# A change to a kernel

A Trainium2 kernel in raw Bass. Each change is traced through the code before it is run; then its result is given, and at the end why.

## The inputs

From the reference program:

~~~python
kernel_name = 'mk_decoder_postln_d1_seqx_r4_445c36'
~~~

The reference program's inputs, by name, type and shape:

~~~text
x: float32 [4, 512, 512]
ctx_1024: float32 [4, 512, 256]
L0_attn_log_decay: float32 [16]
L0_attn_Wq: float32 [512, 512]
L0_attn_Wk: float32 [512, 512]
L0_attn_Wv: float32 [512, 512]
L0_attn_Wo: float32 [512, 512]
L0_attn_Wg1: float32 [512, 32]
L0_attn_Wg2: float32 [32, 512]
L0_attn_norm_w: float32 [512]
L0_xattn_Wq: float32 [128, 256]
L0_xattn_bq: float32 [128]
L0_xattn_Wk: float32 [128, 256]
L0_xattn_bk: float32 [128]
L0_ffn_gate_w: float32 [512, 1536]
L0_ffn_up_w: float32 [512, 1536]
L0_ffn_down_w: float32 [1536, 512]
L0_ffn_gate_scale: float32 [1536]
L0_ffn_up_scale: float32 [1536]
L0_ffn_down_scale: float32 [512]
~~~

## The kernel

This version passes the check below. Parts that the changes do not touch are left out, as marked.

~~~python
from contextlib import ExitStack
import concourse.bass as bass
from concourse import mybir
F32 = mybir.dt.float32
F32R = mybir.dt.float32r
F16 = mybir.dt.float16
BF16 = mybir.dt.bfloat16
U32 = mybir.dt.uint32
I32 = mybir.dt.int32
ALU = mybir.AluOpType
ACT = mybir.ActivationFunctionType
AX_X = mybir.AxisListType.X
P = 128
B, N, D = 4, 512, 512
H, HD = 16, 32
C = N // P
K = D // P
G = K
J = P // HD
CTX = 256
KC = CTX // P
FF = 1536
FT = FF // P
# ... lines 24 to 32 left out
def f32v(ap):
    return ap.bitcast(F32)
def build(nc, x, ctx_in, ld, wq, wk, wv, wo, wg1, wg2, nw, xwq, xbq, xwk, xbk,
# ... lines 36 to 43 left out
    with ExitStack() as top:
        def sem(name):
            return top.enter_context(nc.semaphore(name))
        def sb(name, shape, dt=F32, stack=top):
            return stack.enter_context(nc.sbuf_tensor(name, shape, dt))
        bank = [top.enter_context(nc.psum_tensor(f"bank{i}", [P, 512], F32)) for i in range(8)]
        ident = sb("ident", [P, P])
        wgu = sb("wgu", [P, 2, K, FF], F16)
# ... lines 52 to 57 left out
        with ExitStack() as ph:
            def s1(name, shape, dt=F32):
                return sb(name, shape, dt, ph)
# ... lines 61 to 64 left out
            xt_hi = s1("xt_hi", [P, K, N], F32R)
            xt_lo = s1("xt_lo", [P, K, N], F32R)
            qt_hi = s1("qt_hi", [P, N], F32R)
            qt_lo = s1("qt_lo", [P, N], F32R)
            kt_hi = s1("kt_hi", [P, N], F32R)
            kt_lo = s1("kt_lo", [P, N], F32R)
            v = s1("v", [P, C, D])
            probs = s1("probs", [P, C, J, P])
            qf = s1("qf", [P, N])
            kf = s1("kf", [P, N])
# ... lines 75 to 81 stand in the diff
            state = s1("state", [P, C - 1, HD])
            decay = s1("decay", [P, G, J, P])
            qdec = s1("qdec", [P, G, P])
            kdec_t = s1("kdec_t", [P, H])
            head_rows = s1("head_rows", [P, J])
            ramp_p = s1("ramp_p", [P, 1])
# ... lines 88 to 101 stand in the diff
            mv = s1("mv", [P, C, 2])
            var_e = s1("var_e", [P, C])
            rstd = s1("rstd", [P, C])
            ldb = s1("ldb", [P, H])
            ldp = s1("ldp", [P, G])
            nw_p = s1("nw_p", [P, K])
            wq_raw = wdn[:, 4:12, :].rearrange("p f d -> p (f d)").bitcast(F32).rearrange("p (k d) -> p k d", k=K)
# ... lines 109 to 115 stand in the diff
            diff = osq[:, 1, :]
            ramp_i = qd[:, 0, 0, :].bitcast(I32)
            ramp = qd[:, 0, 1, :]
            wv_loaded, wo_loaded = sem("wv_loaded"), sem("wo_loaded")
            FIRST, REST = slice(0, P), slice(P, D)
# ... lines 121 to 137 left out
            b5_ps, b5_done, g1h_done = sem("b5_ps"), sem("b5_done"), sem("g1h_done")
            qhi_done, q_split, khi_done, k_split = sem("qhi_done"), sem("q_split"), sem("khi_done"), sem("k_split")
            qd_ready = sem("qd_ready")
            sc_ps, probs_done, pv_done, og_done = sem("sc_ps"), sem("probs_done"), sem("pv_done"), sem("og_done")
            state_step, sq_ready, ss_ps, ss_done = sem("state_step"), sem("sq_ready"), sem("ss_ps"), sem("ss_done")
            rs_ready, rs_wide_done, bc_ps, bc_done = sem("rs_ready"), sem("rs_wide_done"), sem("bc_ps"), sem("bc_done")
            oth_done, ot_done, wo_ps, y_done = sem("oth_done"), sem("ot_done"), sem("wo_ps"), sem("y_done")
# ... lines 145 to 159 left out
            SC_BANK = (2, 3, 6, 7)
# ... lines 161 to 163 left out
            def b5_use(name, g):
                return B5_ORDER.index((name, g))
# ... lines 166 to 169 left out
            def b5_read(b, n):
                return 1 + B5_USES * b + n + 1
            def heads(b, nb):
# ... lines 173 to 213 stand in the diff
                        ("q", 0, 0), ("k", 0, 0), ("q_split", 0, 0), ("setup", 0, 4), ("k_split", 0, 0),
                        ("v", 0, 0), ("v", 0, 1), ("setup", 0, 5), ("q_decay", 0, 0), ("v", 0, 2), ("prep", 0, 0),
                        ("v", 0, 3), ("k_turned", 0, 0), ("g1", 0), ("wo", 0), ("tables", 0)]
            def last_batch():
                b, g = B - 1, G - 1
                st = heads(b, None)
                weights = st.index(("k", b, g)) + 1
# ... lines 221 to 235 stand in the diff
                    stage(*st)
                with eng.Fori(0, B - 1) as i:
                    for st in heads(i, i + 1) + outputs_and_values(i, i + 1):
                        stage(*st)
                for st in last_batch():
                    if st[0] == "X":
# ... lines 242 to 262 left out
        with ExitStack() as ph:
# ... lines 264 to 301 left out
            xp_ps, xp_done, xhi_done, exp_done = sem("xp_ps"), sem("xp_done"), sem("xhi_done"), sem("exp_done")
# ... lines 303 to 311 left out
            def share(first, end, quarter):
                return [first + (end - first) * (quarter + i) // 4 for i in range(2)]
            def sq_piece(n):
                i, f4, k = n // (3 * K), n // K % 3, n % K
                dst = (fu_hi, fu_lo)[n // FT][:, n % FT, :].bitcast(BF16)
                return dst, wgu[:, i, k, f4 * 512:(f4 + 1) * 512]
            CT, QK, AT, XM, X2T = 0, KC, KC + 10, KC + 14, KC + 18
            def en_use(m):
                return KC + 2 + 4 * (m // 2) + m % 2
            def x1t_use(t):
# ... lines 322 to 329 stand in the diff
                return XP_USES * b + n + 1
            def xp_read(b, n):
                return 2 + XP_USES * b + n + 1
            def xhi(b, n):
                return len(HIGHS) * b + HIGHS.index(n) + 1
            X_STAGES = [[], [("ctx",)], [("qk",)], [("en", 0, 1)], [("x1t", 0, 1)], [("en", 2, 3)], [("x1t", 2, 3)],
                        [("at", 0, 1)], [("at", 2, 3)], [("xm", 0)], [("xm", 1)], [("xm", 2), ("xm", 3)],
                        [("x2t", 0, 1)], [("x2t", 2, 3)], [], []]
# ... lines 338 to 364 left out
            def sync_phase2(sp):
                def first_loads():
                    sp.wait_ge(pa_ps, pa_result(B - 1, pa_use("v", C - 1)))
# ... lines 368 to 374 left out
                def later_loads():
                    sp.wait_ge(pa_ps, PA_USES * (B + 1))
# ... lines 377 to 448 left out
            def scalar_phase2(act):
# ... lines 450 to 454 left out
                def x_stage(b, st):
# ... lines 456 to 490 left out
                    elif st[0] == "x2t":
                        for t in st[1:]:
                            high(b, X2T + t, x2t_hi[:, :, t * P:(t + 1) * P], blocks(b, X2T + t), func=ACT.Copy,
                                 scale=X2_SCALE)
                def fuse_high(i, f):
                    act.wait_ge(gu_done, 2 + i * FT + f + 1)
                    nc.scalar.activation(fu_hi[:, f, :], fu[:, f % 2, :], ACT.Copy).then_inc(fhi_done, 1)
# ... lines 498 to 510 left out
            def tensor_phase2(pe):
                def column_norms():
                    pe.wait_ge(const2, 3)
                    pe.wait_ge(og_done, 1 + B * G)
                    for n in range(SQ):
# ... lines 516 to 522 left out
                        for f in range(4):
                            col = (k * 2 + i) * FT + f4 * 4 + f
                            mm = nc.tensor.matmul(bank[4][:, col:col + 1], sq_piece(n)[0][:, f * P:(f + 1) * P],
                                                  ones[:], start=True, stop=True)
                    mm.then_inc(norms_done, 1)
                def three(out_, a_hi, a_lo, b_hi, b_lo, ks):
                    for k in ks:
                        for q, (a, bb) in enumerate(((a_hi, b_hi), (a_hi, b_lo), (a_lo, b_hi))):
# ... lines 531 to 538 stand in the diff
                def x_stage(b, st):
                    if st[0] == "weights":
                        pe.wait_ge(xw_loaded, 32)
                        pe.wait_ge(qkv_done, qkv_read(B - 1, pa_use("q", G - 1)))
                        for i in range(2):
                            for k in range(KC):
                                mm = nc.tensor.transpose(bank[0][:, (i * KC + k) * P:(i * KC + k + 1) * P],
                                                         xw_raw[:, i, k * P:(k + 1) * P], ident[:])
                        mm.then_inc(xw_ps, 1)
                    elif st[0] == "norms":
                        column_norms()
                    elif st[0] == "ctx":
                        if isinstance(b, int):
                            pe.wait_ge(xw_done, 2)
                            pe.wait_ge(qkv_done, QKV_USES * B)
                        pe.wait_ge(cn_loaded, 16 * (b + 1))
                        for k in range(KC):
                            turn(b, CT + k, lambda t: cn[:, t, k * P:(k + 1) * P], range(C))
# ... lines 557 to 563 stand in the diff
                        for t in st[1:]:
                            pe.wait_ge(x1_loaded[t], 16 * (b + 1))
                            turn(b, x1t_use(t), lambda k: x1n[:, t, k * P:(k + 1) * P], range(K))
                    elif st[0] == "en":
# ... lines 568 to 574 stand in the diff
                    elif st[0] == "at":
                        for m in st[1:]:
                            pe.wait_ge(xp_done, xp_read(b, en_use(m)))
                            turn(b, AT + m, lambda k: att[:, m, k * P:(k + 1) * P], range(K))
                    elif st[0] == "xm":
# ... lines 580 to 586 stand in the diff
                    elif st[0] == "x2t":
                        for t in st[1:]:
                            pe.wait_ge(x2_ready, b * C + t + 1)
                            turn(b, X2T + t, lambda k: x2n[:, t, k * P:(k + 1) * P], range(K))
                def inner_tile(i, f):
                    if f == 0:
                        pe.wait_ge(xp_done, xp_read(i, X2T + C - 1))
                    pe.wait_ge(gu_done, i * FT + f + 1)
                    for w, (first_bank, ready) in enumerate(((0, g_ps), (2, u_ps))):
                        for k in range(K):
                            for q, xt in enumerate((x2t_hi, x2t_lo)):
                                mm = nc.tensor.matmul(bank[first_bank + f % 2][:], wgu[:, w, k, f * P:(f + 1) * P],
                                                      xt[:, k, :], start=(k + q == 0), stop=(k == K - 1 and q == 1))
                        mm.then_inc(ready, 1)
                def down_tile(i, t):
# ... lines 602 to 605 left out
                    for f in range(FT):
                        if t == 0 and f >= FT - 2:
                            pe.wait_ge(flo_done, 2 + i * FT + f + 1)
                        for q, fa in enumerate((fu_hi, fu_lo)):
                            mm = nc.tensor.matmul(bank[4 + t % 2][:], fa[:, f, t * P:(t + 1) * P], wdn[:, f, :],
                                                  start=(f + q == 0), stop=(f == FT - 1 and q == 1))
                    mm.then_inc(dn_ps, 1)
# ... lines 613 to 769 left out
        with nc.Block() as block:
# ... lines 771 to 834 left out
            def _(pool):
                def set_up(part):
# ... lines 837 to 849 left out
                    elif part == 3:
                        for k in range(K):
                            pool.wait_ge(wvo_hi_done, k + 1)
                            nc.gpsimd.tensor_tensor(w_lo["wv"][:, k, :], wv_raw[:, k, :], f32v(w_hi["wv"][:, k, :]),
                                                    ALU.subtract).then_inc(wlo_done, 1)
# ... lines 855 to 871 left out
                def stage(name, b, *a):
# ... lines 873 to 875 left out
                    if name == "wo":
                        for k in range(K):
                            pool.wait_ge(wvo_hi_done, K + k + 1)
                            nc.gpsimd.tensor_tensor(w_lo["wo"][:, k, :], wo_raw[:, k, :], f32v(w_hi["wo"][:, k, :]),
                                                    ALU.subtract).then_inc(wlo_done, 1)
                    elif name == "prep":
# ... lines 882 to 890 left out
                        nc.gpsimd.tensor_tensor(dst, piece, magic[:, r % 2, :], ALU.subtract).then_inc(prep_done, 1)
                    elif name == "q_decay":
                        g = a[0]
                        m = b * G + g
                        if g >= 2 or not isinstance(b, int):
                            pool.wait_ge(pv_done, 4 * (m - 1))
                        if isinstance(b, int) and g == 0:
                            pool.wait_ge(tables_done, 1)
                        pool.wait_ge(qkv_done, qkv_read(b, pa_use("q", g)))
                        nc.gpsimd.tensor_tensor(
                            qd[:, g % 2, :, :], qf[:, P:N].rearrange("p (c s) -> p c s", c=C - 1),
# ... lines 902 to 908 stand in the diff
                        n = b * C + c + 1
                        pool.wait_ge(mv_ready, n)
# ... lines 911 to 917 left out
            def _(act):
                def set_up(part):
# ... lines 920 to 926 left out
                    elif part == 3:
                        act.wait_ge(ramps_done, 3)
                        act.wait_ge(ldp_loaded, 16 * J)
                        nc.scalar.activation(kdec_t[:], ldb[:], ACT.Exp, scale=ramp_p[:, 0:1])
                        for g in range(G):
                            mm = nc.scalar.activation(qdec[:, g, :], ramp, ACT.Exp, scale=ldp[:, g:g + 1],
                                                      bias=ldp[:, g:g + 1])
                        mm.then_inc(tables_done, 1)
                def stage(name, b, *a):
# ... lines 936 to 951 left out
                    elif name == "x":
                        t = a[0]
                        act.wait_ge(pa_ps, pa_result(b, t))
                        nc.scalar.activation(xt_hi[:, :, t * P:(t + 1) * P],
                                             bank[x_bank(b, t)][:].rearrange("p (k c) -> p k c", k=K), ACT.Copy
                                             ).then_inc(xth_done, 1)
                    elif name in ("q", "k", "v"):
                        n = pa_use(name, a[0])
                        m = b * G + a[0]
                        dst = {"q": qf[:], "k": kf[:], "v": v[:, a[0], :]}[name]
                        act.wait_ge(pa_ps, pa_result(b, n))
# ... lines 963 to 968 stand in the diff
                    elif name == "q_split":
                        m = b * G + a[0]
                        act.wait_ge(qkv_done, qkv_read(b, pa_use("q", a[0])))
                        if a[0] > 0 or not isinstance(b, int):
                            act.wait_ge(sc_ps, m)
                        nc.scalar.activation(qt_hi[:], qf[:], ACT.Copy).then_inc(qhi_done, 1)
                    elif name == "k_split":
                        act.wait_ge(qkv_done, qkv_read(b, pa_use("k", a[0])))
                        nc.scalar.activation(kt_hi[:], kf[:], ACT.Copy).then_inc(khi_done, 1)
                    elif name == "g1":
                        act.wait_ge(b5_ps, b5_result(b, b5_use("g1", 0)))
                        nc.scalar.activation(g1_st[:], bank[5][:], ACT.Copy).then_inc(g1h_done, 1)
# ... lines 981 to 987 stand in the diff
                        if isinstance(b, int) and b == 0 and a[0] == 0:
                            act.wait_ge(tables_done, 1)
                        turned = bank[5][:, 0:(C - 1) * P].rearrange("p (c s) -> p c s", c=C - 1)
                        for j in range(J):
                            h = a[0] * J + j
                            r = slice(j * HD, (j + 1) * HD)
                            mm = nc.scalar.activation(kn[:, :, r], turned[:, :, r], ACT.Identity,
                                                      scale=kdec_t[:, h:h + 1])
# ... lines 996 to 1003 stand in the diff
                        n = b * G + g + 1
                        act.wait_ge(rs_ready, n)
                        act.wait_ge(bc_ps, n)
                        nc.scalar.activation(rs_wide[:].rearrange("p c (j e) -> p (c j) e", j=J),
# ... lines 1008 to 1019 stand in the diff
                pe.sem_inc(pa_ps, PA_USES)
                pe.sem_inc(wo_ps, 1)
# ... lines 1022 to 1031 stand in the diff
                        pe.wait_ge(b5_done, b5_read(b, b5_use("state", g)))
                    span = slice(c * P, (c + 1) * P)
                    for j in range(J):
                        cols = slice((g * J + j) * HD, (g * J + j + 1) * HD)
                        mm = nc.tensor.matmul(bank[4][j * HD:(j + 1) * HD, span], v[:, c, cols], probs[:, c, j, :],
                                              start=(c == 0), stop=(c == 0), skip_group_check=True)
                    if c >= 1:
                        for j in range(J):
                            r = slice(j * HD, (j + 1) * HD)
                            mm = nc.tensor.matmul(bank[4][r, span], state[r, c - 1, :], qd[r, g % 2, c - 1, :],
                                                  start=False, stop=True, skip_group_check=True)
                    mm.then_inc(pv_done, 1)
                def stage(name, b, *a):
                    first_batch = isinstance(b, int) and b == 0
                    if name == "x":
# ... lines 1047 to 1054 left out
                        for k in range(K):
                            mm = nc.tensor.transpose(bank[x_bank(b, t)][:, k * P:(k + 1) * P],
                                                     xy[:, t, k * P:(k + 1) * P], ident[:])
                        mm.then_inc(pa_ps, 1)
                    elif name in ("q", "k"):
# ... lines 1060 to 1071 left out
                        mm.then_inc(pa_ps, 1)
                    elif name == "v":
# ... lines 1074 to 1076 left out
                        for k in range(K):
                            if first_batch and t == 0:
                                pe.wait_ge(wlo_done, k + 1)
                            for i, (xt, wt) in enumerate(((xt_hi, w_hi), (xt_hi, w_lo), (xt_lo, w_hi))):
                                mm = nc.tensor.matmul(bank[n % 2][:], xt[:, k, t * P:(t + 1) * P], wt["wv"][:, k, :],
                                                      start=(k + i == 0), stop=(k == K - 1 and i == 2))
                        mm.then_inc(pa_ps, 1)
                    elif name == "g1":
                        if first_batch:
                            pe.wait_ge(wlo_done, K + 2)
                        pe.wait_ge(b5_done, b5_free(b, b5_use("g1", 0)))
                        for k in range(K):
                            for i, (wt, xt) in enumerate(((wg1_a, xt_hi), (wg1_b, xt_lo))):
                                mm = nc.tensor.matmul(bank[5][:], wt[:, k, :], xt[:, k, :],
                                                      start=(k + i == 0), stop=(k == K - 1 and i == 1))
                        mm.then_inc(b5_ps, 1)
                    elif name == "scores":
                        g = a[0]
                        m = b * G + g
                        pe.wait_ge(q_split, m + 1)
                        pe.wait_ge(k_split, m + 1)
                        pe.wait_ge(probs_done, 1 + J * m)
                        if g == 0:
                            pe.wait_ge(y_done, 1 + C * b)
                        for c in range(C):
                            ch = slice(c * P, (c + 1) * P)
                            for i, (kt, qt) in enumerate(((kt_hi, qt_hi), (kt_hi, qt_lo), (kt_lo, qt_hi))):
                                for j in range(J):
                                    r = slice(j * HD, (j + 1) * HD)
                                    mm = nc.tensor.matmul(bank[SC_BANK[j]][:, ch], kt[r, ch], qt[r, ch],
                                                          start=(i == 0), stop=(i == 2))
                        mm.then_inc(sc_ps, 1)
                    elif name == "values":
                        values(b, *a)
                    elif name == "k_turned":
                        g = a[0]
                        pe.wait_ge(qkv_done, qkv_read(b, pa_use("k", g)))
                        pe.wait_ge(b5_done, b5_free(b, b5_use("kn", g)))
                        for c in range(C - 1):
                            mm = nc.tensor.transpose(bank[5][:, c * P:(c + 1) * P], kf[:, c * P:(c + 1) * P], ident[:])
                        mm.then_inc(b5_ps, 1)
                    elif name == "state":
# ... lines 1119 to 1124 stand in the diff
                                cols = slice((g * J + j) * HD, (g * J + j + 1) * HD)
                                mm = nc.tensor.matmul(bank[5][j * HD:(j + 1) * HD, c * HD:(c + 1) * HD],
                                                      kn[:, c, j * HD:(j + 1) * HD], v[:, c, cols],
                                                      start=True, stop=True)
                        mm.then_inc(b5_ps, 1)
# ... lines 1130 to 1135 stand in the diff
                        pe.wait_ge(head_rows_step, 1 + J)
                        pe.wait_ge(wqk_lo_done, 4)
# ... lines 1138 to 1145 stand in the diff
                        mm.then_inc(ss_ps, 1)
# ... lines 1147 to 1173 stand in the diff
            @block.vector
            def _(dve):
                def in_two_parts(n, w, w_raw, part, cols):
# ... lines 1177 to 1179 left out
                    nc.vector.tensor_tensor(w_lo[w][:, :, cols], w_raw[:, :, cols], f32v(w_hi[w][:, :, cols]),
                                            ALU.subtract).then_inc(wqk_lo_done, 1)
                def set_up(part):
                    if part == 0:
                        dve.sem_inc(b5_done, 1)
                        dve.sem_inc(probs_done, 1)
# ... lines 1186 to 1191 stand in the diff
                        dve.wait_ge(head_rows_step, 1)
                        for j in range(J):
# ... lines 1194 to 1209 left out
                    elif part == 5:
# ... lines 1211 to 1219 left out
                        for k in range(K):
                            nc.vector.tensor_scalar(wo_raw[:, k, :], wo_raw[:, k, :], nw_p[:, k:k + 1],
                                                    GROUP_SCALE ** 0.5 / 2, ALU.mult, ALU.mult).then_inc(wo_scaled, 1)
                def x1(b, c):
                    dve.wait_ge(rstd_ready, b * C + c + 1)
                    nc.vector.tensor_scalar(xy[:, c, :], xy[:, c, :], mv[:, c, 0:1], rstd[:, c:c + 1],
                                            ALU.subtract, ALU.mult).then_inc(x1_ready, 1)
                def stage(name, b, *a):
# ... lines 1228 to 1240 left out
                    elif name == "x":
# ... lines 1242 to 1244 left out
                        nc.vector.tensor_tensor(xt_lo[sl], bank[x_bank(b, t)][:].rearrange("p (k c) -> p k c", k=K),
                                                f32v(xt_hi[sl]), ALU.subtract).then_inc(xt_done, 1)
                    elif name == "q_split":
                        dve.wait_ge(qhi_done, b * G + a[0] + 1)
                        nc.vector.tensor_tensor(qt_lo[:], qf[:], f32v(qt_hi[:]), ALU.subtract).then_inc(q_split, 1)
                    elif name == "k_split":
                        dve.wait_ge(khi_done, b * G + a[0] + 1)
                        nc.vector.tensor_tensor(kt_lo[:], kf[:], f32v(kt_hi[:]), ALU.subtract).then_inc(k_split, 1)
                    elif name == "g1":
                        dve.wait_ge(g1h_done, b + 1)
                        q = slice(HD, 2 * HD)
                        nc.vector.tensor_tensor(g1_st[q, :], bank[5][q, :], f32v(g1_st[q, :]), ALU.subtract
                                                ).then_inc(b5_done, 1)
# ... lines 1258 to 1261 left out
                    elif name == "probs":
                        g = a[0]
                        dve.wait_ge(sc_ps, b * G + g + 1)
                        for j in range(J):
                            nc.vector.tensor_tensor(
                                probs[:, :, j, :], bank[SC_BANK[j]][:].rearrange("p (c s) -> p c s", c=C),
                                decay[:, g, j, :].unsqueeze(1).to_broadcast([P, C, P]), ALU.mult
                                ).then_inc(probs_done, 1)
                    elif name == "state":
                        g = a[0]
                        m = b * G + g
                        dve.wait_ge(b5_ps, b5_result(b, b5_use("state", g)))
                        nc.vector.tensor_copy(state[:, 0, :], bank[5][:, 0:HD]).then_inc(state_step, 1)
                        for c in range(1, C - 1):
                            dve.wait_ge(state_step, 2 * m + c)
                            nc.vector.scalar_tensor_tensor(
                                out=state[:, c, :], in0=state[:, c - 1, :], scalar=qdec[:, g, P - 1:P],
                                in1=bank[5][:, c * HD:(c + 1) * HD], op0=ALU.mult, op1=ALU.add
                                ).then_inc((state_step, b5_done)[c // (C - 2)], 1)
                    elif name == "gated":
                        g = a[0]
                        if g == 0:
# ... lines 1284 to 1290 stand in the diff
                        g = a[0]
                        dve.wait_ge(ss_ps, b * G + g + 1)
                        nc.vector.tensor_scalar(ss_e[:, g, :], bank[4][:, 0:C * J], EPS * GROUP_SCALE, None, ALU.add
                                                ).then_inc(ss_done, 1)
# ... lines 1295 to 1307 stand in the diff
                        dve.wait_ge(wo_ps, 1 + n)
                        dve.wait_ge(y_loaded[c], 16 * (b + 1))
                        nc.vector.tensor_tensor(xy[:, c, :], bank[6 + c % 2][:], xy[:, c, :], ALU.add
# ... lines 1311 to 1324 left out
def kernel(**inputs):
# ... lines 1326 to 1331 left out
    for name in _INS:
        a = _np.ascontiguousarray(inputs[name])
        arrays[f"in_{name}_dram"] = a
        args.append(nc.dram_tensor(f"in_{name}_dram", a.shape, _mybir.dt.from_np(a.dtype), kind="ExternalInput").ap())
    args.append(nc.dram_tensor("out_0_dram", (B, N, D), _mybir.dt.float32, kind="ExternalOutput").ap())
# ... lines 1337 to 1339 left out
~~~

## The check

Each version is built for the chip and then run in the instruction-level simulator with its race detector on. The run must end, and the outputs must be finite and agree with the reference within bounds. A version can fail by a data race, a semaphore race, a deadlock, NaN or inf, wrong values, a read of memory that it has not written, or a refusal by the build. The simulator fills memory that was never written with NaN and refuses most reads of bytes that still belong to an earlier tile. The race detector takes semaphore waits and drains, with what follows from them, as order. Queue order serves between TensorE's matmuls and transposes, except in the row-tile case below; on another engine it does not order a compute instruction's write after an earlier compute instruction's read, whatever the distance. It also counts as data races, when nothing orders them, two engines on one PSUM bank and 32-partition quadrant, reads included; two matmuls from different row tiles of one tiling mode into one bank and quadrant; and two Pool instructions in which different Q7 cores both read or both write the same 16 partitions, the cores being counted from each operand's start partition. A wait on an engine's compute instruction covers its earlier compute instructions. Most reads of SBUF or PSUM bytes last written under another tensor's name are refused, padding included.

## Change 1, to the kernel above

~~~diff
--- before.py
+++ after.py
@@ -75,7 +75,7 @@
             qd = s1("qd", [P, 2, C - 1, P])
             kn = s1("kn", [P, C - 1, P])
             g1_st = s1("g1_st", [P, N], F32R)
-            gt = s1("gt", [P, C, P])
+            gt = qf[:]
             wg1_a = s1("wg1_a", [P, K, P], F32R)
             wg1_b = s1("wg1_b", [P, K, P], F32R)
             wg2_st = s1("wg2_st", [P, D], F32R)
@@ -88,14 +88,14 @@
             ramp_pi = s1("ramp_pi", [P, 1], I32)
             raw = s1("raw", [P, 2, 512])
             magic = s1("magic", [P, 2, 512])
-            rs_wide = s1("rs_wide", [P, C, P])
+            osq = s1("osq", [P, C, P])
+            rs_wide = osq
             w_hi["wo"] = s1("wo_hi", [P, K, D], F32R)
             w_lo["wo"] = s1("wo_lo", [P, K, D], F32R)
-            og = s1("og", [P, G, N])
-            ot_hi = s1("ot_hi", [P, 2, K, P], F32R)
-            ot_lo = s1("ot_lo", [P, 2, K, P], F32R)
+            og = s1("og", [P, 2, N])
+            ot_hi = s1("ot_hi", [P, G, N], F32R)
+            ot_lo = s1("ot_lo", [P, G, N], F32R)
             xy = s1("xy", [P, C, D])
-            osq = s1("osq", [P, C, P])
             ss_e = s1("ss_e", [P, G, C * J])
             rs = s1("rs", [P, G, C * J])
             bst = s1("bst", [P, 6])
@@ -109,7 +109,8 @@
             wk_raw = (wgu[:, 0, 1:4, :].rearrange("p k f -> p (k f)").bitcast(F32)[:, 0:K * D]
                       .rearrange("p (k d) -> p k d", k=K))
             wv_raw = probs[:].rearrange("p c j n -> p c (j n)")
-            wo_raw = og[:]
+            wo_raw = (wgu[:, 1, 1:4, :].rearrange("p k f -> p (k f)").bitcast(F32)[:, 0:K * D]
+                      .rearrange("p (k d) -> p k d", k=K))
             g1raw = raw[:, 0, :].rearrange("p (k m) -> p k m", k=K)
             g2raw = raw[:, 1, :]
             diff_i = osq[:, 0, :].bitcast(I32)
@@ -173,41 +174,39 @@
                 st = []
                 for g in range(G):
                     later = (b, g + 1) if g < G - 1 else (nb, 0)
-                    scores = [("scores", b, g)]
-                    if g >= 2:
-                        scores.append(("heads_back", b, g - 2))
-                    scores.append(("probs", b, g))
+                    scores = [("scores", b, g), ("probs", b, g)]
                     if g == G - 1 and nb is None:
                         return st + scores
                     q = [("q",) + later]
-                    st += q + scores if g == 0 else scores + q
-                    st.append(("q_decay",) + later)
+                    if g == 0:
+                        st += q + scores
+                    else:
+                        st += scores + [("ss", b, g - 1)] + q
+                    st += [("q_decay",) + later, ("state", b, g), ("q_split",) + later]
                     if g >= 1:
-                        st.append(("ss", b, g - 1))
-                    st += [("state", b, g), ("q_split",) + later]
+                        st.append(("wide", b, g - 1))
                     if g in (1, 3):
                         st.append(("prep", b, (2, 5)[g // 2]))
                     st.append(("k",) + later)
+                    if g >= 1:
+                        st.append(("heads_back", b, g - 1))
                     for c in range(C):
                         if g == G - 2 and nb is not None:
                             st.append(("x", nb, c))
+                        if c == C - 1:
+                            st.append(("gate", b, g))
                         st.append(("values", b, g, c))
                         if c == 0:
                             st.append(("k_split",) + later)
-                        if c == 1:
-                            st.append(("gate", b, g))
-                    st.append(("gated", b, g))
-                    st.append(("k_turned",) + later)
-                    if g >= 1:
-                        st.append(("wide", b, g - 1))
-                    st.append(("prep", b, (1, 3, 4, 6)[g]))
+                        if c == 1 and g >= 1:
+                            st.append(("ot", b, g - 1))
+                    st += [("gated", b, g), ("k_turned",) + later, ("prep", b, (1, 3, 4, 6)[g])]
                 return st
             def outputs_and_values(b, nb):
                 g = G - 1
-                return [("g1", nb), ("ss", b, g), ("v", nb, 0), ("heads_back", b, g - 1), ("prep", b, 7),
-                        ("wide", b, g), ("v", nb, 1), ("heads_back", b, g), ("ot", b, 0), ("ot", b, 1),
-                        ("v", nb, 2), ("out", b, 0), ("prep", b, 8), ("ot", b, 2), ("v", nb, 3), ("out", b, 1),
-                        ("ot", b, 3), ("out", b, 2), ("prep", nb, 0), ("out", b, 3), ("end", b)]
+                return [("v", nb, 0), ("ss", b, g), ("g1", nb), ("wide", b, g), ("v", nb, 1), ("prep", b, 7),
+                        ("v", nb, 2), ("heads_back", b, g), ("ot", b, g), ("v", nb, 3), ("out", b, 0), ("prep", b, 8),
+                        ("out", b, 1), ("out", b, 2), ("prep", nb, 0), ("out", b, 3), ("end", b)]
             def first_batch_start():
                 return [("setup", 0, 0), ("masks", 0, 0), ("masks", 0, 1), ("x", 0, 0), ("x", 0, 1), ("setup", 0, 1),
                         ("x", 0, 2), ("x", 0, 3), ("setup", 0, 2), ("masks", 0, 2), ("masks", 0, 3), ("setup", 0, 3),
@@ -221,15 +220,15 @@
                 ctx = st.index(("values", b, g - 1, 2))
                 return [("X", "first loads")] + st[:weights] + [("X", "loads"), ("X", "weights")] + st[weights:ctx] + [
                     ("X", "ctx")] + st[ctx:] + [
-                    ("X", "qk"), ("ss", b, g - 1), ("state", b, g), ("prep", b, 5), ("X", "en", 0, 1), ("gate", b, g),
-                    ("values", b, g, 0), ("values", b, g, 1), ("values", b, g, 2), ("values", b, g, 3),
-                    ("gated", b, g), ("X", "x1t", 0, 1), ("ss", b, g), ("wide", b, g - 1), ("prep", b, 6),
-                    ("X", "en", 2, 3), ("heads_back", b, g - 1), ("X", "x1t", 2, 3), ("prep", b, 7),
-                    ("wide", b, g), ("heads_back", b, g), ("X", "at", 0, 1), ("X", "at", 2, 3), ("prep", b, 8),
-                    ("ot", b, 0), ("ot", b, 1), ("out", b, 0), ("X", "squares", 0), ("X", "xm", 0),
-                    ("out", b, 1), ("ot", b, 2), ("X", "squares", 1), ("X", "xm", 1), ("ot", b, 3),
+                    ("ss", b, g - 1), ("X", "qk"), ("state", b, g), ("prep", b, 5), ("wide", b, g - 1), ("X", "en", 0, 1),
+                    ("heads_back", b, g - 1), ("values", b, g, 0), ("values", b, g, 1), ("ot", b, g - 1),
+                    ("values", b, g, 2), ("gate", b, g), ("values", b, g, 3), ("gated", b, g),
+                    ("X", "x1t", 0, 1), ("ss", b, g), ("X", "en", 2, 3), ("prep", b, 6), ("wide", b, g),
+                    ("X", "x1t", 2, 3), ("prep", b, 7), ("X", "at", 0, 1), ("heads_back", b, g), ("ot", b, g),
+                    ("X", "at", 2, 3), ("prep", b, 8),
+                    ("out", b, 0), ("X", "squares", 0), ("X", "xm", 0), ("out", b, 1), ("X", "squares", 1), ("X", "xm", 1),
                     ("X", "squares", 2), ("X", "xm", 2), ("X", "squares", 3), ("X", "xm", 3), ("out", b, 2),
-                    ("X", "x2t", 0, 1), ("out", b, 3), ("X", "norms"), ("X", "x2t", 2, 3), ("end", b),
+                    ("X", "x2t", 0, 1), ("out", b, 3), ("X", "x2t", 2, 3), ("X", "norms"), ("end", b),
                     ("X", "scales")]
             def run(eng, stage, x_stage, inner_tile, down_tile, tail=None):
                 for st in first_batch_start():
@@ -322,8 +321,13 @@
                 return KC + 4 + 4 * (t // 2) + t % 2
             HIGHS = ([CT + k for k in range(KC)] + [QK, QK + 1] + [x1t_use(t) for t in range(C)]
                      + [AT + m for m in range(C)] + [X2T + t for t in range(C)])
+            EN0 = KC + 2
+            def first_x(b):
+                return isinstance(b, int) and b == 0
             def xp(b, n):
-                return bank[(0 if isinstance(b, int) and b == 0 else 6) + n % 2]
+                if first_x(b):
+                    return bank[n % 2 if n < EN0 else n % 4]
+                return bank[6 + n % 2]
             def xp_result(b, n):
                 return XP_USES * b + n + 1
             def xp_free(b, n):
@@ -531,8 +535,15 @@
                             mm = nc.tensor.matmul(out_, a(k), bb(k), start=(k == 0 and q == 0),
                                                   stop=(k == len(ks) - 1 and q == 2))
                     return mm
+                def wait_for_bank(b, n):
+                    if not first_x(b) or n < EN0 + 2:
+                        pe.wait_ge(xp_done, xp_free(b, n))
+                    elif n < EN0 + 4:
+                        pe.wait_ge(probs_done, 1 + J * G * B)
+                    else:
+                        pe.wait_ge(xp_done, xp_read(b, n - 4))
                 def turn(b, n, src, ks):
-                    pe.wait_ge(xp_done, xp_free(b, n))
+                    wait_for_bank(b, n)
                     for k in ks:
                         mm = nc.tensor.transpose(xp(b, n)[:, k * P:(k + 1) * P], src(k), ident[:])
                     mm.then_inc(xp_ps, 1)
@@ -557,7 +568,7 @@
                     elif st[0] == "qk":
                         pe.wait_ge(xp_done, xp_read(b, CT + KC - 1))
                         for i in range(2):
-                            pe.wait_ge(xp_done, xp_free(b, QK + i))
+                            wait_for_bank(b, QK + i)
                             three(xp(b, QK + i)[:], lambda k: xw_hi[:, i, k, :], lambda k: xw_lo[:, i, k, :],
                                   lambda k: ct_hi[:, k, :], lambda k: ct_lo[:, k, :], range(KC)).then_inc(xp_ps, 1)
                     elif st[0] == "x1t":
@@ -568,7 +579,7 @@
                         if st[1] == 0:
                             pe.wait_ge(xp_done, xp_read(b, QK + 1))
                         for m in st[1:]:
-                            pe.wait_ge(xp_done, xp_free(b, en_use(m)))
+                            wait_for_bank(b, en_use(m))
                             mc = slice(m * P, (m + 1) * P)
                             three(xp(b, en_use(m))[:], lambda k: qk_hi[:, 0, mc], lambda k: qk_lo[:, 0, mc],
                                   lambda k: qk_hi[:, 1, :], lambda k: qk_lo[:, 1, :], range(1)).then_inc(xp_ps, 1)
@@ -580,7 +591,7 @@
                         t = st[1]
                         if t == 0:
                             pe.wait_ge(xp_done, xp_read(b, AT + C - 1))
-                        pe.wait_ge(xp_done, xp_free(b, XM + t))
+                        wait_for_bank(b, XM + t)
                         tc = slice(t * P, (t + 1) * P)
                         three(xp(b, XM + t)[:], lambda k: x1t_hi[:, k, tc], lambda k: x1t_lo[:, k, tc],
                               lambda k: att_hi[:, k, :], lambda k: att_lo[:, k, :], range(K)).then_inc(xp_ps, 1)
@@ -902,7 +913,7 @@
                             qdec[:, g, :].unsqueeze(1).to_broadcast([P, C - 1, P]), ALU.mult).then_inc(qd_ready, 1)
                     elif name == "ss":
                         g = a[0]
-                        pool.wait_ge(ss_done, b * G + g + 1)
+                        pool.wait_ge(ss_done, 1 + b * G + g + 1)
                         nc.gpsimd.tensor_tensor(rs[:, g, :], ss_e[:, g, :], neg_half[:], ALU.pow).then_inc(rs_ready, 1)
                     elif name == "out":
                         c = a[0]
@@ -963,6 +974,7 @@
                         if name == "q" and (a[0] > 0 or not isinstance(b, int)):
                             act.wait_ge(q_split, m)
                             act.wait_ge(qd_ready, m)
+                            act.wait_ge(og_done, m)
                         if name == "k" and (a[0] > 0 or not isinstance(b, int)):
                             act.wait_ge(k_split, m)
                         nc.scalar.activation(dst, bank[n % 2][:], ACT.Silu).then_inc(qkv_done, 1)
@@ -981,7 +993,7 @@
                     elif name == "gated":
                         n = b * G + a[0] + 1
                         act.wait_ge(og_done, 1 + n)
-                        nc.scalar.activation(osq[:], og[:, a[0], :].rearrange("p (c s) -> p c s", c=C), ACT.Square
+                        nc.scalar.activation(osq[:], og[:, a[0] % 2, :].rearrange("p (c s) -> p c s", c=C), ACT.Square
                                              ).then_inc(sq_ready, 1)
                     elif name == "k_turned":
                         act.wait_ge(b5_ps, b5_result(b, b5_use("kn", a[0])))
@@ -996,8 +1008,10 @@
                         mm.then_inc(b5_done, 1)
                     elif name == "gate":
                         act.wait_ge(b5_ps, b5_result(b, b5_use("gate", a[0])))
-                        act.wait_ge(og_done, b * G + a[0] + 1)
-                        nc.scalar.activation(gt[:], bank[5][:].rearrange("p (c d) -> p c d", c=C), ACT.Tanh, scale=0.5
+                        if not isinstance(b, int) or b < B - 1 or a[0] < G - 1:
+                            act.wait_ge(q_split, b * G + a[0] + 2)
+                            act.wait_ge(qd_ready, b * G + a[0] + 2)
+                        nc.scalar.activation(gt, bank[5][:], ACT.Tanh, scale=0.5
                                              ).then_inc(b5_done, 1)
                     elif name == "wide":
                         g = a[0]
@@ -1008,12 +1022,10 @@
                                              rs[:, g, :].unsqueeze(2).to_broadcast([P, C * J, HD]), ACT.Copy
                                              ).then_inc(rs_wide_done, 1)
                     elif name == "ot":
-                        c = a[0]
-                        if c == 0:
-                            act.wait_ge(bc_done, 1 + G * (b + 1))
-                        act.wait_ge(wo_ps, 1 + b * C + max(c - 1, 0))
-                        nc.scalar.activation(ot_hi[:, c % 2, :, :], og[:, :, c * P:(c + 1) * P], ACT.Copy
-                                             ).then_inc(oth_done, 1)
+                        g = a[0]
+                        act.wait_ge(bc_done, 1 + b * G + g + 1)
+                        act.wait_ge(wo_ps, 1 + b * C)
+                        nc.scalar.activation(ot_hi[:, g, :], og[:, g % 2, :], ACT.Copy).then_inc(oth_done, 1)
                 run(act, stage, *scalar_phase2(act))
             @block.tensor
             def _(pe):
@@ -1022,10 +1034,7 @@
                 pe.sem_inc(bc_ps, 1)
                 def values(b, g, c):
                     if c == 0:
-                        if g == 0:
-                            pe.wait_ge(bc_done, 1 + b * G)
-                        else:
-                            pe.wait_ge(ss_done, b * G + g)
+                        pe.wait_ge(ss_done, 1 + b * G + g)
                         pe.wait_ge(probs_done, 1 + J * (b * G + g + 1))
                     if c == 1:
                         pe.wait_ge(qd_ready, b * G + g + 1)
@@ -1119,6 +1128,7 @@
                         g = a[0]
                         if g == 0:
                             pe.wait_ge(qkv_done, qkv_read(b, V0 + C - 1))
+                            pe.wait_ge(bc_done, 1 + b * G)
                         pe.wait_ge(b5_done, b5_free(b, b5_use("state", g)))
                         for c in range(C - 1):
                             for j in range(J):
@@ -1130,6 +1140,8 @@
                     elif name == "gate":
                         g = a[0]
                         pe.wait_ge(b5_done, b5_free(b, b5_use("gate", g)))
+                        if g >= 1:
+                            pe.wait_ge(bc_done, 1 + b * G + g)
                         nc.tensor.matmul(bank[5][:], wg2_st[:, g * P:(g + 1) * P], g1_st[:], start=True, stop=True
                                          ).then_inc(b5_ps, 1)
                     elif name == "tables":
@@ -1138,8 +1150,6 @@
                     elif name == "ss":
                         g = a[0]
                         pe.wait_ge(sq_ready, b * G + g + 1)
-                        if g in (1, 2):
-                            pe.wait_ge(bc_done, 1 + b * G + g)
                         for c in range(C):
                             mm = nc.tensor.matmul(bank[4][:, c * J:(c + 1) * J], osq[:, c, :], head_rows[:],
                                                   start=True, stop=True)
@@ -1147,27 +1157,29 @@
                     elif name == "heads_back":
                         g = a[0]
                         pe.wait_ge(rs_wide_done, b * G + g + 1)
-                        if g < 2:
-                            pe.wait_ge(og_done, 1 + b * G + g + 2)
-                        elif g == 2:
-                            pe.wait_ge(ss_done, G * (b + 1))
+                        if g < G - 1:
+                            pe.wait_ge(b5_done, b5_read(b, b5_use("state", g + 1)))
+                        elif isinstance(b, int) and b == B - 1:
+                            pe.wait_ge(b5_done, b5_read(b, b5_use("gate", g)))
                         else:
-                            pe.wait_ge(bc_done, 1 + b * G + g)
+                            pe.wait_ge(b5_done, b5_read(b + 1, b5_use("g1", 0)))
                         for c in range(C):
-                            mm = nc.tensor.transpose(bank[4][:, c * P:(c + 1) * P], rs_wide[:, c, :], ident[:])
+                            mm = nc.tensor.transpose(bank[5][:, c * P:(c + 1) * P], rs_wide[:, c, :], ident[:])
                         mm.then_inc(bc_ps, 1)
                     elif name == "out":
                         c = a[0]
                         if first_batch or not isinstance(b, int):
                             pe.wait_ge(wlo_done, 2 * K + 2)
-                        pe.wait_ge(ot_done, b * C + c + 1)
                         if c == 0:
+                            pe.wait_ge(ot_done, b * G + G - 1)
                             pe.wait_ge(probs_done, 1 + J * G * (b + 1))
                         if c >= 2:
                             pe.wait_ge(y_done, 1 + b * C + c - 1)
                         for k in range(K):
+                            if c == 0 and k == K - 1:
+                                pe.wait_ge(ot_done, b * G + G)
                             for i, (ot, wt) in enumerate(((ot_hi, w_hi), (ot_hi, w_lo), (ot_lo, w_hi))):
-                                mm = nc.tensor.matmul(bank[6 + c % 2][:], ot[:, c % 2, k, :], wt["wo"][:, k, :],
+                                mm = nc.tensor.matmul(bank[6 + c % 2][:], ot[:, k, c * P:(c + 1) * P], wt["wo"][:, k, :],
                                                       start=(k + i == 0), stop=(k == K - 1 and i == 2))
                         mm.then_inc(wo_ps, 1)
                 run(pe, stage, *tensor_phase2(pe))
@@ -1186,6 +1198,7 @@
                         dve.sem_inc(y_done, 1)
                         dve.sem_inc(og_done, 1)
                         dve.sem_inc(bc_done, 1)
+                        dve.sem_inc(ss_done, 1)
                         for t in range(C):
                             dve.sem_inc(x1_stored[t], 16)
                         nc.vector.memset(head_rows[:], 0.0).then_inc(head_rows_step, 1)
@@ -1284,7 +1297,7 @@
                             dve.wait_ge(wlo_done, 2 * K + 2)
                         dve.wait_ge(b5_done, b5_read(b, b5_use("gate", g)))
                         dve.wait_ge(pv_done, C * (b * G + g + 1))
-                        nc.vector.scalar_tensor_tensor(out=og[:, g, :], in0=gt[:].rearrange("p c s -> p (c s)"),
+                        nc.vector.scalar_tensor_tensor(out=og[:, g % 2, :], in0=gt,
                                                        scalar=1.0, in1=bank[4][:], op0=ALU.add, op1=ALU.mult
                                                        ).then_inc(og_done, 1)
                     elif name == "ss":
@@ -1295,13 +1308,13 @@
                     elif name == "heads_back":
                         g = a[0]
                         dve.wait_ge(bc_ps, 1 + b * G + g + 1)
-                        nc.vector.tensor_tensor(og[:, g, :], og[:, g, :], bank[4][:], ALU.mult
+                        nc.vector.tensor_tensor(og[:, g % 2, :], og[:, g % 2, :], bank[5][:], ALU.mult
                                                 ).then_inc(bc_done, 1)
                     elif name == "ot":
-                        c = a[0]
-                        dve.wait_ge(oth_done, b * C + c + 1)
-                        nc.vector.tensor_tensor(ot_lo[:, c % 2, :, :], og[:, :, c * P:(c + 1) * P],
-                                                f32v(ot_hi[:, c % 2, :, :]), ALU.subtract).then_inc(ot_done, 1)
+                        g = a[0]
+                        dve.wait_ge(oth_done, b * G + g + 1)
+                        nc.vector.tensor_tensor(ot_lo[:, g, :], og[:, g % 2, :], f32v(ot_hi[:, g, :]), ALU.subtract
+                                                ).then_inc(ot_done, 1)
                     elif name == "out":
                         c = a[0]
                         n = b * C + c + 1
~~~

### Trace

1. Hunks in the diff's order.
   - `gt` becomes `qf[:]`.
   - `rs_wide` becomes `osq`; `og` shrinks to two slots; `ot_hi`/`ot_lo` become `[P, G, N]`.
   - `wo_raw` moves from `og` to `wgu[:, 1, 1:4]`.
   - `heads`, `outputs_and_values` and `last_batch` are reordered.
   - `xp` uses banks 0 to 3 for the first X batch, with `wait_for_bank`.
   - Pool `ss` waits one higher on `ss_done`.
   - ACT `q`, `gated`, `gate` and `ot` change waits and slots.
   - PE `values`, `state`, `gate`, `ss`, `heads_back` (bank 4 to bank 5) and `out` change.
   - DVE adds `dve.sem_inc(ss_done, 1)`; `gated`, `heads_back` and `ot` follow the new slots.

2. Space. `gt` frees 2048 B, one of `rs_wide`/`osq` frees 2048, `og` frees 4096, and each `ot` adds 4096. The net is 0 bytes. Addresses between `gt` and `ss_e` shift by a few KiB, and the overlay by the second phase is in lines left out.

3. Does `gate` write `qf` before its q readers finish? In group g, `q(g+1)` precedes `gate(g)`. The readers are ACT and DVE `q_split` and Pool `q_decay`. With m = b*G+g+1, the waits `q_split >= b*G+g+2` and `qd_ready >= b*G+g+2` are m+1, the counts after use m. The DVE split waits on `qhi_done`, so ACT's read is covered. At b=3, g=3 the waits are skipped, but `gate(3,2)` already waited for 16, the last use.

4. Does `q` overwrite a `gt` still being read? `q` with m = g+1 follows `gate(g-1)`. `gated` index m-2 leaves `og_done` at 1+(m-1) = m, which is `act.wait_ge(og_done, m)`. At m=1 it is 1, the seed. At m=4 it needs index 2; index 3 writes `gt` only after this q. For `gate(3,3)`, with no q ahead of it, PE waits `bc_done >= 1+12+3`, which is `heads_back(3,2)`, later on DVE than `gated(3,2)`. Ordered.

5. `osq` shared with `rs_wide`. `wide(g)` overwrites squares that PE `ss` reads: `rs_ready` follows `ss_done`, which follows `ss_ps`. Pool's `1 + b*G + g + 1` matches the new seed of 1. The next `gated` Square must follow PE's transposes of `rs_wide`: it waits `og_done`, DVE did `heads_back(g-1)` before `gated(g)`, and that waited `bc_ps`. Across batches `heads_back(b,3)` also comes first on DVE. No gap remains.

6. `og` slots. Does DVE `gated(g)` overwrite `og[g%2]` while its own `ot(g-2)` reads it? DVE queue order does not count. `gated` waits `pv_done` for `values(g)`; PE `values(g,0)` waits `ss_done >= 1+b*G+g`, i.e. DVE `ss(g-1)`, issued after `ot(g-2)`. For (1,0) that is `ss(0,3)`, after `ot(0,2)`; for (1,1) `ss(1,0)`, after `ot(0,3)`. ACT's copy is covered by `oth_done`. The in-place multiply in `heads_back` follows ACT's Square through `sq_ready`, `ss`, `wide` and `bc_ps`.

7. `ot` and `out`. ACT `ot(g)` waits `bc_done >= 1+b*G+g+1`, the count after that `heads_back`, and `wo_ps >= 1+b*C`, all outputs of the previous batch. PE reads k=0..2 after `ot_done >= b*G+3` and k=3 after `b*G+4`. The lhsT `ot[:, k, c*P:(c+1)*P]` is features by tokens, as before.

8. Bank 4. `values(g)` must follow DVE's reads in `gated(g-1)` and `ss(g-1)`: the `ss_done` wait covers both. `ss` follows `sq_ready`, hence `gated`. No other writer falls inside the four `values` of a group, so the `has_written` bits cleared by c=0 survive; the Trainium skill's PSUM page says a start clears the bank in each written quadrant.

9. Bank 5. Order is `state(g)`, `heads_back(g-1)`, `gate(g)`, `k_turned(g+1)`. `heads_back` waits for the state read. `gate(g>=1)` waits `bc_done >= 1+b*G+g`, exactly `heads_back(g-1)`. `heads_back(b,3)` waits `g1` of b+1, issued earlier; the next user `state(b+1,0)` waits `bc_done >= 1+(b+1)*G`. In the last batch it waits for `gate(3)`. The relative order of kn, g1, state and gate is unchanged, so the `b5_use` numbering still fits.

10. X ring. KC=2 gives EN0=4. Uses 0 to 3 alternate banks 0 and 1; 4 and 5 follow 2 and 3 through `xp_free`. Uses 6 and 7 take banks 2 and 3, last read by `probs`: `1 + J*G*B` = 65 covers all. Use 8 waits for read 4. `inner_tile` waits for read 23, hence all earlier. Could `xp_done` come out of order with four in flight? Its incrementers are left out; the names `xhi_done` and `exp_done` separate ACT's part, so one engine is plausible but not shown.

11. `wo_raw` in `wgu`. The byte offset is 5*1536*2 = 15360, aligned; 8192 B fit in 9216, apart from `wk_raw` at index 0. Pool `prep` later overwrites it: do the Pool reads in `wo` precede? The retained `wlo_done >= 2K+2` wait in DVE `gated` leads through `og_done`, `sq_ready`, `ss_ps` and `ss_done` to Pool `ss(0,0)`, so every later `prep` is ordered. `prep(0,0)`'s target is left out.

12. Deadlock. Each new wait names a stage earlier in the shared list: `gate` needs `q_split(g+1)`, `heads_back(g-1)` needs `state(g)`, `values(g)` needs `ss(g-1)`, and the last one needs `g1`. Moving `norms` is safe for bank 4: PE passed `heads_back(3,3)`, which implies the last DVE `ss` read.

13. Forecast. No printed line leaves a conflict open. The riskiest new access is `gt` in `qf`, closed by `act.wait_ge(og_done, m)` and the `q_split`/`qd_ready` waits. What remains is the unseen second-phase overlay, where `qf` now lives longer; a failure there would be a race. A pass is expected.

Verdict before the run: it passes the check (chance of passing: 77 in 100).

### Result

The version passed the check.

## Why change 1 passed

A near version failed with a data race:

~~~text
RaceCondition: Single-core race (core 0)
WRITE(qf) without proper synchronization with prior op READ(qf) which is Pool instruction #36, but this WRITE is only synchronized with Pool instructions through #35.
Prior Instruction I-437 :  PL TensorTensor wait:S[qkv_done]>=1 out=[dt.float32@qd_set:[[768, 128], [1, 384]]] in=[dt.float32@qf_set+128:[[512, 128], [1, 384]], dt.float32@qdec_set:[[512, 128], [0, 3], [1, 128]]] op=AluOpType.mult  update:S[qd_ready]++1
[cut]
~~~

From that version to this one:

~~~diff
--- before.py
+++ after.py
@@ -973,5 +973,7 @@
                         act.wait_ge(pa_ps, pa_result(b, n))
                         if name == "q" and (a[0] > 0 or not isinstance(b, int)):
-                            act.wait_ge(og_done, 1 + m - 1)
+                            act.wait_ge(q_split, m)
+                            act.wait_ge(qd_ready, m)
+                            act.wait_ge(og_done, m)
                         if name == "k" and (a[0] > 0 or not isinstance(b, int)):
                             act.wait_ge(k_split, m)
~~~

The easiest place to break is `gt = qf[:]`: one buffer now holds q and then the gate. ACT `q` must wait for the readers of both.

The gate's reader is DVE `gated`, covered by `act.wait_ge(og_done, m)`. The readers of q are ACT and DVE `q_split` and Pool `q_decay`. For m ≥ 2 the preceding `gate` on ACT has already waited `q_split` and `qd_ready` up to m, so `og_done` would suffice there. At m = 1 no gate has run. `og_done` is already 1 from `dve.sem_inc(og_done, 1)`, so `act.wait_ge(og_done, m)` orders nothing. Only `act.wait_ge(qd_ready, m)` holds the write back behind Pool's read.

The near version had only `act.wait_ge(og_done, 1 + m - 1)`, which is the same value m. Its message names the Pool read I-437, with `wait:S[qkv_done]>=1` and output in the first `qd` slot: `q_decay` of group 0 in the first batch. The cut message does not name the writing instruction; it is likely the ACT Silu of `q` at m = 1. The deciding rule is in the message: a WRITE needs synchronization with a prior READ, here synchronized only through Pool #35 while the read is #36.

On a chip. No chip run of this version is shown, and a pass in the simulator leaves that open.

The trace in hindsight. The forecast was right. Steps 3 and 4 decided it. Step 4 noted "At m=1 it is 1, the seed" but tested only readers of `gt` there; that the retained `qd_ready` wait alone covers Pool's read at m = 1 was never worked out, though step 13 names the wait.

Step 11's chain does not carry "so every later `prep` is ordered": `prep(0,1)` ends group 0, after `wo` and before Pool's `ss(0,0)` in group 1, so that chain does not reach it. Its target is left out, as is that of `prep(0,0)`.

Step 10's single incrementer of `xp_done` was a guess from names, and step 2's second-phase overlay rested on left-out lines. The pass settles these for the simulator only.

To carry over. When a buffer is aliased to a second use, check each writer against the readers of both uses at the first trip, where a seeded semaphore satisfies the new wait at once and only the older waits order anything.
